# A change to a kernel

A Trainium2 kernel in raw Bass. Each change is traced through the code before it is run; then its result is given, and at the end why.

## The inputs

From the reference program:

~~~python
kernel_name = 'mk_recurrent_d1_jaxref_r8_2f67fb'
~~~

The reference program's inputs, by name, type and shape:

~~~text
L0_attn_x: float32 [4, 512, 128]
L0_attn_W_dkv: float32 [128, 32]
L0_attn_W_uk: float32 [32, 512]
L0_attn_W_uv: float32 [32, 512]
L0_attn_W_dq: float32 [128, 64]
L0_attn_W_uq: float32 [64, 512]
L0_attn_W_qr: float32 [64, 256]
L0_attn_W_kr: float32 [128, 32]
L0_attn_W_out: float32 [512, 128]
L0_attn_idx_wq: float32 [128, 256]
L0_attn_idx_wk: float32 [128, 64]
L0_attn_idx_w: float32 [4]
L0_attn_raw_delta: float32 [16]
L0_ffn_wqkv: float32 [2, 128, 1536]
L0_ffn_q_scale: float32 [2, 64]
L0_ffn_k_scale: float32 [2, 64]
L0_ffn_wo: float32 [2, 512, 128]
L0_ffn_ln_g: float32 [2, 128]
L0_ffn_ln_b: float32 [2, 128]
L0_ffn_w1: float32 [2, 128, 682]
L0_ffn_b1: float32 [2, 682]
L0_ffn_w2: float32 [2, 341, 128]
L0_ffn_b2: float32 [2, 128]
~~~

## The kernel

This version passes the check below. Parts that the changes do not touch are left out, as marked.

~~~python
from contextlib import ExitStack
import numpy as np
import concourse.bass as bass
from concourse import mybir
B, L, D = 4, 512, 128
P = 128
TILES = L // P
WIN = 64
NW_T = P // WIN
CKV, CQ, ROPE, HALF = 32, 64, 32, 16
HEADS, DH = 8, 64
IDX_HEADS = 4
TOPK = 96
FAR = TOPK - WIN
# ... lines 15 to 18 left out
PAIRS = HEADS // 2
SLOTS = 2 * WIN
SCALE = float((DH + ROPE) ** -0.5)
NEG = -1.0e30
RB = 8
GR = P // 32
class Columns:
    def __init__(self):
        self.at, self.n = {}, 0
    def add(self, name, width):
# ... lines 29 to 115 left out
class Region:
    def __init__(self, full):
        self.full, self.jobs, self.read = full, {}, None
    def start(self, pe, job, read, count):
        assert job not in self.jobs, job
        self.jobs[job] = len(self.jobs) + 1
# ... lines 122 to 125 left out
        self.jobs[job] = len(self.jobs) + 1
    def nth(self, job):
        return self.jobs[job]
class Signals:
    def __init__(self, sem):
# ... lines 131 to 171 left out
        self.keys_zeroed = sem("keys_zeroed")
        self.ckvs_ready = sem("ckvs_ready")
        self.qc_ready = sem("qc_ready")
# ... lines 175 to 179 left out
        self.qb_ready = sem("qb_ready")
# ... lines 181 to 188 left out
        self.idx_loaded0 = sem("idx_loaded0")
        self.idx_loaded1 = sem("idx_loaded1")
# ... lines 191 to 195 left out
        self.far_ready = sem("far_ready")
        self.vfar_ready = sem("vfar_ready")
        self.joined = sem("joined")
        self.jmax_ready = sem("jmax_ready")
        self.bias_ready = sem("bias_ready")
        self.jprob_ready = sem("jprob_ready")
        self.jrecip_ready = sem("jrecip_ready")
        self.jnormed = sem("jnormed")
        self.jpT_ready = sem("jpT_ready")
        self.blocks_ready = sem("blocks_ready")
# ... lines 206 to 212 stand in the diff
        self.w_full = sem("w_full")
        self.u_full = sem("u_full")
        self.regions = [self.x_full, self.y_full, self.z_full, self.w_full, self.u_full]
class Core:
    pass
def project(nc, b, k, scope):
    F, U32 = mybir.dt.float32, mybir.dt.uint32
    ALU, ACT, AX = mybir.AluOpType, mybir.ActivationFunctionType, mybir.AxisListType
    a, C, W = k.sems, k.C, k.W
    def sb(name, shape, dt=F):
        return k.sb(name, shape, dt, scope)
# ... lines 224 to 238 left out
    nmax, nbias = sb("nmax", [P, TILES, HEADS]), sb("nbias", [P, TILES, HEADS])
    rsum, rrec = sb("rsum", [P, TILES, HEADS]), sb("rrec", [P, TILES, HEADS])
# ... lines 241 to 245 left out
    rX, rY, rZ = Region(a.x_full), Region(a.y_full), Region(a.z_full)
    rW, rU = Region(a.w_full), Region(a.u_full)
# ... lines 248 to 254 left out
    def tile(i):
        return slice(i * P, (i + 1) * P)
    K, Q = 0, 1
    with nc.Block() as block:
        @block.tensor
        def _(pe):
            mm = nc.tensor.matmul
# ... lines 262 to 268 left out
            mm(k.Y[:, 0, :], W("idxk2"), k.xnT[:, WIN:], start=True, stop=True).then_inc(rY.full, 1)
# ... lines 270 to 272 left out
            last.then_inc(rX.full, 1)
# ... lines 274 to 302 left out
            def spread_k(l, c):
# ... lines 304 to 308 left out
                last.then_inc(rW.full, 1)
# ... lines 310 to 316 left out
            def scores(l, i):
                reg, r = pair(i)
                r.start(pe, f"s{l}.{i}", a.masked_ready, TILES * l + i + 1)
                for h in range(HEADS):
                    for w in range(NW_T):
                        t0 = i * P + w * WIN
# ... lines 323 to 331 left out
            def weigh_values(l, i):
# ... lines 333 to 339 left out
                last.then_inc(rW.full, 1)
            for l in range(LAYERS):
# ... lines 342 to 352 left out
                pe.wait_ge(a.k_ready, PAIRS * (l + 1))
# ... lines 354 to 372 left out
                mm(k.X[:, 0, :], C("mean_ones"), hT[:, WIN:], start=True, stop=True).then_inc(rX.full, 1)
                rY.start(pe, f"var{l}", a.lnh_ready, l + 1)
                pe.wait_ge(a.sqh_ready, l + 1)
                mm(k.Y[:, 0, :], C("mean_ones"), sq[:, 0, :], start=True, stop=True).then_inc(rY.full, 1)
# ... lines 377 to 414 left out
        def _(act):
# ... lines 416 to 451 left out
            def exps(l, i):
                act.wait_ge(a.nbias_ready, TILES * l + i + 1)
                for h in range(HEADS):
                    last = op(S[:, i, h, :], S[:, i, h, :], ACT.Exp, bias=nbias[:, i, h:h + 1],
                              scale=rnorm[:, Q, h // 2, i, h % 2:h % 2 + 1], accum_out=rsum[:, i, h:h + 1])
                last.then_inc(a.prob_ready, 1)
# ... lines 458 to 465 left out
            for l in range(LAYERS):
# ... lines 467 to 487 left out
                op(rn[:, :], lnr[:, :], ACT.Exp, scale=-0.5).then_inc(a.rstdh_ready, 1)
                act.wait_ge(a.hn_ready, l + 1)
                op(hng[:, :], hn[:, :], ACT.Identity, bias=W("lnb", l, 1), scale=W("lng", l, 1)).then_inc(a.hng_ready, 1)
                for j, (off, n) in enumerate(HCH):
                    reg, r = pair(j)
                    act.wait_ge(r.full, r.nth(f"up{l}.{j}"))
                    if j >= 2:
                        act.wait_ge(a.hid_ready, 3 * l + j - 1)
                    op(gl[0:n, j % 2, :], reg[0:n, 0, :], ACT.Gelu, bias=W("b1g", 3 * l + j, 1, rows=n)).then_inc(a.gelu_ready, 1)
# ... lines 497 to 499 left out
        def _(dve):
            ve = nc.vector
            step = [0]
            def link(ins):
                step[0] += 1
                ins.then_inc(a.dve_step, 1)
                dve.wait_ge(a.dve_step, step[0])
# ... lines 507 to 515 left out
            for i in range(TILES):
                ve.tensor_scalar(xn[:, i, :], k.x_in[:, i, :], mv[:, i, 0:1], rstd[:, i:i + 1], ALU.subtract,
                                 ALU.mult).then_inc(a.xn_ready, 1)
# ... lines 519 to 545 left out
            def shift_tokens(src, off):
                link(ve.tensor_copy(hT[0:64, WIN:], src[0:64, off:off + L]))
                ve.tensor_copy(hT[64:128, WIN:], src[64:128, off - 1:off - 1 + L]).then_inc(a.hT_ready, 1)
            def parts(l, n):
# ... lines 550 to 552 left out
                dve.wait_ge(r.full, r.nth(f"qk{l}.{n}"))
# ... lines 554 to 558 left out
                ve.scalar_tensor_tensor(pa[:, n % 2, :], reg[:, 0, :], W("qks", 4 * l + 2 * (1 - which), 1), C(cos),
                                        ALU.mult, ALU.mult).then_inc(a.parts_ready, 1)
            def inverse_norms(l, which):
# ... lines 562 to 564 left out
                if which == Q:
                    ve.reciprocal(r, r).then_inc(a.rn_ready, 1)
# ... lines 567 to 571 left out
            def norm_k(l, c):
                dve.wait_ge(a.ab_ready, 8 * l + c + 1)
                dve.wait_ge(rW.full, rW.nth(f"rk{l}.{c}"))
                link(ve.tensor_tensor(kZ[half(0), c, 0, WIN:], ab[half(0), c, :], k.Wb[half(0), :], ALU.mult))
                ve.tensor_tensor(kZ[half(1), c, 1, WIN:], ab[half(1), c, :], k.Wb[half(1), :], ALU.mult).then_inc(a.k_ready, 1)
            def mask_max(l, i):
                reg, r = pair(i)
                dve.wait_ge(r.full, r.nth(f"s{l}.{i}"))
                ve.tensor_tensor(S[:, i, :, :], reg.rearrange("p a (h s) -> p (a h) s", h=4),
                                 C("mask_f0" if i == 0 else "mask_f").unsqueeze(1).broadcast_to([P, HEADS, SLOTS]),
                                 ALU.add).then_inc(a.masked_ready, 1)
                dve.wait_ge(a.masked_ready, TILES * l + i + 1)
                ve.tensor_reduce(nmax[:, i, :], S[:, i, :, :], AX.X, ALU.max, negate=True).then_inc(a.max_ready, 1)
                dve.wait_ge(a.max_ready, TILES * l + i + 1)
                ve.tensor_tensor(nbias[:, i, :].rearrange("p (c e) -> p c e", e=2),
                                 nmax[:, i, :].rearrange("p (c e) -> p c e", e=2), rnorm[:, Q, :, i, :],
                                 ALU.mult).then_inc(a.nbias_ready, 1)
            def recips(l, i):
                dve.wait_ge(a.prob_ready, TILES * l + i + 1)
                ve.reciprocal(rrec[:, i, :], rsum[:, i, :]).then_inc(a.recip_ready, 1)
            def copy_o(l, i):
                dve.wait_ge(rW.full, rW.nth(f"o{l}.{i}"))
                ve.tensor_copy(oT[:, :, tile(i)], k.Wb.rearrange("p (c t) -> p c t", c=PAIRS)).then_inc(a.o_ready, 1)
            x, off = k.xnT, WIN
            dve.wait_ge(a.xnT_ready, 1)
            for l in range(LAYERS):
# ... lines 598 to 630 left out
                dve.wait_ge(rU.full, rU.nth(f"wo{l}"))
                ve.tensor_tensor(x1[:, 1:], k.Ub, x[:, off:off + L], ALU.add).then_inc(a.x1_ready, 1)
                dve.wait_ge(a.x1_ready, l + 1)
                shift_tokens(x1, 1)
                dve.wait_ge(rX.full, rX.nth(f"mean{l}"))
                ve.tensor_tensor(hc[:, :], hT[:, WIN:], k.X[:, 0, :], ALU.subtract).then_inc(a.hc_ready, 1)
# ... lines 637 to 639 left out
                ve.tensor_tensor(hn[:, :], hc[:, :], rn[:, :], ALU.mult).then_inc(a.hn_ready, 1)
                for j, (o, n) in enumerate(HCH):
                    reg, r = pair(j)
                    dve.wait_ge(r.full, r.nth(f"up{l}.{j}"))
                    dve.wait_ge(a.gelu_ready, 3 * l + j + 1)
                    ve.scalar_tensor_tensor(hid[0:n, j, :], reg[0:n, 1, :], W("b1a", 3 * l + j, 1, rows=n),
                                            gl[0:n, j % 2, :], ALU.add, ALU.mult).then_inc(a.hid_ready, 1)
                dve.wait_ge(rU.full, rU.nth(f"down{l}"))
                ve.scalar_tensor_tensor(x2[:, 1:], k.Ub, W("b2", l, 1), x1[:, 1:], ALU.add, ALU.add).then_inc(a.x2_ready, 1)
                dve.wait_ge(a.x2_ready, l + 1)
                x, off = x2, 1
def latents(nc, b, k, scope):
    F, BF = mybir.dt.float32, mybir.dt.bfloat16
    ALU, ACT = mybir.AluOpType, mybir.ActivationFunctionType
# ... lines 654 to 660 stand in the diff
    qa, krot = sb("qa", [P, 2, L]), sb("krot", [P, L])
    q3s = sb("q3s", [P, 2, 2, 3, L], BF)
    rest = sb("rest", [P, 2, FAR * 32])
    rX, rY, rZ, rW = Region(a.x_full), Region(a.y_full), Region(a.z_full), Region(a.w_full)
    rU = Region(a.u_full)
    SOFT = ("kr", "qr0", "qr1")
    def tile(i):
        return slice(i * P, (i + 1) * P)
    def soft_region(n):
        return (k.X, rX) if n % 2 == 0 else (k.Y, rY)
    def rank_region(j):
        return (k.Y, rY) if j % 2 == 0 else (k.X, rX)
    def xr_parts(j):
# ... lines 674 to 680 stand in the diff
        if s == 0:
            return rest[:, 0, 0:TILES * 32].rearrange("p (i d) -> p i d", d=32)
        if s <= TILES:
            return rest[:, s % 2, :].rearrange("p (r d) -> p r d", d=32)
        return rest[:, s % 2, 0:L]
    with nc.Block() as block:
        @block.tensor
        def _(pe):
            mm = nc.tensor.matmul
# ... lines 690 to 692 left out
            mm(k.X[:, 1, :], W("kr4p"), xnT, start=True, stop=True).then_inc(rX.full, 1)
            rZ.start(pe, "ckv", a.cq_ready, 1)
            mm(k.Z[0:CQ, 1, :], W("dq"), xnT, start=True, stop=True)
            mm(k.Z[:, 0, :], W("dkv4"), xnT, start=True, stop=True).then_inc(rZ.full, 1)
# ... lines 697 to 702 left out
            last.then_inc(rW.full, 1)
            pe.wait_ge(a.cq_ready, 1)
            for c in range(2):
# ... lines 706 to 708 left out
                mm(reg[:, 1, :], W("qrp", c * P, P, rows=CQ), cqT[:, :], start=True, stop=True).then_inc(r.full, 1)
            rU.start(pe, "qc0", a.qc_ready, 1)
            mm(k.Ub, k.m1[:, 0:P], cqT[:, :], start=True, stop=True).then_inc(rU.full, 1)
            rU.start(pe, "qc1", a.qc_ready, 2)
            mm(k.Ub, k.m1[:, P:2 * P], cqT[:, :], start=True, stop=True).then_inc(rU.full, 1)
            pe.wait_ge(a.soft_ready, 1)
            for j in range(TILES):
# ... lines 716 to 722 stand in the diff
        def _(act):
            op = nc.scalar.activation
            def softplus_log(n):
                reg, r = soft_region(n)
                act.wait_ge(r.full, r.nth(SOFT[n]))
# ... lines 728 to 731 left out
                op(mag[:, :, :], mag[:, :, :], ACT.Exp, scale=-1.0).then_inc(a.expn_ready, 1)
                act.wait_ge(a.expn_ready, n + 1)
                op(mag[:, :, :], mag[:, :, :], ACT.Ln, bias=1.0).then_inc(a.log_ready, 1)
            def hi(s):
                if s == 0:
                    act.wait_ge(a.ckvs_ready, 1)
                elif s <= TILES:
                    reg, r = rank_region(s - 1)
                    act.wait_ge(r.full, r.nth(f"xr{s - 1}"))
                elif s <= TILES + 2:
                    act.wait_ge(a.qc_ready, s - TILES)
                else:
                    act.wait_ge(a.qa_ready, s - TILES - 2)
                op(jobs[s][1][0], jobs[s][0], ACT.Copy).then_inc(a.hi_ready, 1)
            def mid(s):
                act.wait_ge(a.rest_ready, s + 1)
                op(jobs[s][1][1], rest_of(s), ACT.Copy).then_inc(a.mid_ready, 1)
# ... lines 749 to 763 stand in the diff
                mid(s - 1)
            mid(len(jobs) - 1)
        @block.gpsimd
        def _(pool):
            tt = nc.gpsimd.tensor_tensor
            for c in range(2):
                pool.wait_ge(a.soft_ready, c + 2)
# ... lines 771 to 777 stand in the diff
            ve = nc.vector
            step = [0]
            def link(ins):
                step[0] += 1
                ins.then_inc(a.l_step, 1)
                dve.wait_ge(a.l_step, step[0])
            def softplus(n):
                reg, r = soft_region(n)
                dve.wait_ge(a.log_ready, n + 1)
                ve.scalar_tensor_tensor(soft[:, n, :, :], reg, 0.0, mag[:, :, :], ALU.max,
                                        ALU.add).then_inc(a.soft_ready, 1)
                dve.wait_ge(a.soft_ready, n + 1)
            def rotate(dst, n, done):
                link(ve.tensor_tensor(prod[:, 0, :], soft[:, n, 0, :], C("tab_a_c"), ALU.mult))
                link(ve.tensor_tensor(prod[:, 1, :], soft[:, n, 1, :], C("tab_a_s"), ALU.mult))
                ve.tensor_tensor(dst, prod[:, 0, :], prod[:, 1, :], ALU.add).then_inc(done, 1)
            def take_hi(s):
                dve.wait_ge(a.hi_ready, s + 1)
                if s >= 2:
                    dve.wait_ge(a.lo_ready, s - 1)
                ve.tensor_tensor(rest_of(s), jobs[s][0], jobs[s][1][0], ALU.subtract).then_inc(a.rest_ready, 1)
# ... lines 799 to 812 stand in the diff
            rotate(qa[:, 0, :], 1, a.qa_ready)
            softplus(2)
            rotate(qa[:, 1, :], 2, a.qa_ready)
# ... lines 816 to 824 left out
        def _(sp):
            sp.wait_ge(a.lo_ready, len(jobs))
            for kind in range(2):
                for c in range(2):
                    sp.dma_start(k.q_scratch[kind, :, c * P:(c + 1) * P, :].rearrange("q p t -> p q t"),
                                 q3s[:, kind, c, :, :]).then_inc(a.q3_stored, 16)
            sp.wait_ge(a.q3_stored, 64)
def attend(nc, b, k, scope):
    F, BF, FH = mybir.dt.float32, mybir.dt.bfloat16, mybir.dt.float16
    ALU, ACT, AX = mybir.AluOpType, mybir.ActivationFunctionType, mybir.AxisListType
    a, C, W = k.sems, k.C, k.W
    def sb(name, shape, dt=F):
        return k.sb(name, shape, dt, scope)
    QTR = FAR // RB
    NF = TILES * QTR
# ... lines 840 to 853 stand in the diff
    fT, o_sb = sb("fT", [P, P]), sb("o_sb", [P, 2, D])
    rX, rY, rZ, rW = Region(a.x_full), Region(a.y_full), Region(a.z_full), Region(a.w_full)
    O2 = k.PS[:, 6:8, :]
    def tile(i):
        return slice(i * P, (i + 1) * P)
    def quad_region(o):
        return (k.Y, rY) if o % 2 == 0 else (k.Z, rZ)
    with nc.Block() as block:
        @block.tensor
        def _(pe):
            mm = nc.tensor.matmul
            def fetch(n):
                i, q = n // QTR, n % QTR
                pe.wait_ge(a.onehot_ready, n + 1)
                rZ.start(pe, f"gc{n}", a.kc_ready, n + 1)
                for e in range(2):
                    for j in range(i + 1):
                        last = mm(k.Z[0:96, e, :], k.CX[:, j, :], onehot[:, n % 2, j, e * 512:(e + 1) * 512],
                                  start=(j == 0), stop=(j == i))
                last.then_inc(rZ.full, 1)
                rY.start(pe, f"gr{n}", a.kr_far_ready, n + 1)
                for r in range(RB):
                    for j in range(i + 1):
                        last = mm(k.Y[0:96, r // 4, (r % 4) * P:(r % 4 + 1) * P], k.XR[:, j, q * RB + r, :],
                                  onehot[:, n % 2, j, r * P:(r + 1) * P], start=(j == 0), stop=(j == i))
                last.then_inc(rY.full, 1)
            def local_scores(i):
                rX.start(pe, f"ls{i}", a.lmasked, i + 1)
                for h in range(HEADS):
                    c, s0 = h // 4, (h % 4) * P
# ... lines 884 to 891 stand in the diff
                r.start(pe, f"fs{i}.{o}", a.far_ready, OCT * i + o + 1)
                if o == 0:
                    pe.wait_ge(a.kc_ready, QTR * (i + 1))
                    pe.wait_ge(a.kr_far_ready, QTR * (i + 1))
# ... lines 896 to 904 stand in the diff
                pe.wait_ge(a.jnormed, i + 1)
                for h in range(HEADS):
                    last = nc.tensor.transpose(k.X[:, h // 4, (h % 4) * P:(h % 4 + 1) * P], SC[:, i % 2, h, 0:SLOTS], C("ident"))
                last.then_inc(rX.full, 1)
            def weigh(i):
                rW.start(pe, f"pv{i}", a.oT_ready, i + 1)
                pe.wait_ge(a.jpT_ready, i + 1)
                pe.wait_ge(a.blocks_ready, i + 1)
                for e in range(2):
                    for w in range(NW_T):
                        mm(O2[0:CKV, e, :].rearrange("p (t g h) -> p t g h", g=GR, h=HEADS)[:, :, 2 * w:2 * w + 2, :],
                           k.ckvS[:, i, w, :],
# ... lines 917 to 923 stand in the diff
            def project_out(i):
                rX.start(pe, f"so{i}", a.fT_ready, i + 1)
                pe.wait_ge(a.oT_ready, i + 1)
                heads = OT[:, :, :].rearrange("p a (t g h) -> p h g (a t)", g=GR, h=HEADS)
                for h in range(HEADS):
# ... lines 929 to 953 stand in the diff
                                     k.q_scratch[kind, :, :, tile(i)].rearrange("q (c d) t -> d (q c) t", d=32)
                                     ).then_inc(a.q3_loaded, 16)
            def load_idx(n):
                i, q = n // QTR, n % QTR
                if n >= 2:
# ... lines 959 to 1018 stand in the diff
                ins.then_inc(a.d_step, 1)
                dve.wait_ge(a.d_step, step[0])
            def one_hots(n):
                i = n // QTR
                dve.wait_ge(loads[n % 2], 16 * (n // 2 + 1))
                for j in range(i + 1):
# ... lines 1025 to 1073 stand in the diff
                    dve.wait_ge(a.oT_ready, i)
                for g in range(GR):
# ... lines 1076 to 1087 stand in the diff
    cc, rr, ww, ss = layout()
    top = ExitStack()
    with top:
        def sb(name, shape, dt=F, ctx=top):
            return ctx.enter_context(nc.sbuf_tensor(name, shape, dt))
        def sem(name):
# ... lines 1094 to 1103 stand in the diff
        idx_h = sb("idx_h", [P, TILES, 32], FH)
        def C(name, rows=P):
            return consts[0:rows, cc.at[name][0]:cc.at[name][1]]
        def W(name, lo=0, width=None, r0=0, rows=P):
            s = ww.at[name][0] + lo
            return wts[r0:r0 + rows, s:(ww.at[name][1] if width is None else s + width)]
        PS = top.enter_context(nc.psum_tensor("PS", [P, 8, 512], F))
# ... lines 1111 to 1117 stand in the diff
            def S(name, lo, width):
                s = ss.at[name][0] + lo
                return setw[0:64, s:s + width]
            with nc.Block() as block:
                @block.sync
                def _(sp):
# ... lines 1124 to 1130 stand in the diff
                    for h in range(HEADS):
                        nc.tensor.matmul(PS[0:CQ, 0, h * CKV:(h + 1) * CKV], S("uqT", h * CQ, CQ),
                                         S("ukT", h * CKV, CKV), start=True, stop=True)
                        nc.tensor.matmul(PS[0:CKV, 2 + h // 4, (h % 4) * D:(h % 4 + 1) * D],
                                         S("uvT", h * CKV, CKV), S("out", h * D, D),
                                         start=True, stop=True).then_inc(setup_pe, 1)
                @block.scalar
                def _(act):
                    act.wait_ge(loaded, 64)
                    nc.scalar.activation(sig[:, 0:1], W("delta"), ACT.Sigmoid).then_inc(setup_act, 1)
                    act.wait_ge(setup_act, 1)
                    nc.scalar.activation(sig[:, 1:2], sig[:, 0:1], ACT.Sin, bias=C("negpi"),
                                         scale=float(2 * np.pi)).then_inc(setup_act, 1)
                    nc.scalar.activation(sig[:, 2:3], sig[:, 0:1], ACT.Sin, scale=float(np.pi)).then_inc(setup_act, 1)
                @block.vector
                def _(dve):
                    n = [0]
                    def link(ins):
                        n[0] += 1
                        ins.then_inc(setup_dve, 1)
                        dve.wait_ge(setup_dve, n[0])
                    dve.wait_ge(loaded, 64)
                    link(nc.vector.memset(xnT[:, 0:WIN], 0.0))
                    link(nc.vector.tensor_copy(istack[:, :], C("istack", 96)))
# ... lines 1155 to 1157 left out
                    link(nc.vector.tensor_tensor(sig[:, 5:6], sig[:, 1:2], C("sgn"), ALU.mult))
                    link(nc.vector.tensor_scalar(sig[:, 6:7], sig[:, 5:6], -1.0, None, ALU.mult))
                    cosd, sins, neg_sins = sig[:, 4:5], sig[:, 5:6], sig[:, 6:7]
                    for tab in ("tab_a", "tab_b"):
                        tc, ts = C(tab + "_c"), C(tab + "_s")
                        link(nc.vector.tensor_scalar(tmp_t[:, :], tc, sins, None, ALU.mult))
# ... lines 1164 to 1175 stand in the diff
        k.x_in, k.xnT, k.gate, k.idx_h, k.istack, k.m1, k.mo, k.rot_tab = x_in, xnT, gate, idx_h, istack, m1, mo, rot_tab
        k.x_d, k.out_d, k.scratch, k.q_scratch = x_d, out_d, scratch, q_scratch
        every = []
        def loop_sem(name):
# ... lines 1180 to 1185 left out
                nc.gpsimd.sem_clear(s)
            nc.all_engine_barrier()
        with nc.Fori(0, B) as b:
            with ExitStack() as scope:
# ... lines 1190 to 1197 stand in the diff
                    latents(nc, b, k, scope)
                clear_regions()
                with ExitStack() as scope:
                    attend(nc, b, k, scope)
# ... lines 1202 to 1205 left out
def kernel(**inputs):
# ... lines 1207 to 1212 left out
    consts, rots = constants()
    def rows(m, n=P):
# ... lines 1215 to 1258 left out
~~~

## The check

Each version is built for the chip and then run in the instruction-level simulator with its race detector on. The run must end, and the outputs must be finite and agree with the reference within bounds. A version can fail by a data race, a semaphore race, a deadlock, NaN or inf, wrong values, a read of memory that it has not written, or a refusal by the build. The simulator fills memory that was never written with NaN and refuses most reads of bytes that still belong to an earlier tile. The race detector takes semaphore waits and drains, with what follows from them, as order. Queue order serves between TensorE's matmuls and transposes, except in the row-tile case below; on another engine it does not order a compute instruction's write after an earlier compute instruction's read, whatever the distance. It also counts as data races, when nothing orders them, two engines on one PSUM bank and 32-partition quadrant, reads included; two matmuls from different row tiles of one tiling mode into one bank and quadrant; and two Pool instructions in which different Q7 cores both read or both write the same 16 partitions, the cores being counted from each operand's start partition. A wait on an engine's compute instruction covers its earlier compute instructions. Most reads of SBUF or PSUM bytes last written under another tensor's name are refused, padding included.

## Change 1, to the kernel above

~~~diff
--- before.py
+++ after.py
@@ -206,7 +206,8 @@
         self.oT_ready = sem("oT_ready")
         self.fT_ready = sem("fT_ready")
         self.out_ready = sem("out_ready")
-        self.out_stored = sem("out_stored")
+        self.out_stored0 = sem("out_stored0")
+        self.out_stored1 = sem("out_stored1")
         self.x_full = sem("x_full")
         self.y_full = sem("y_full")
         self.z_full = sem("z_full")
@@ -654,7 +655,7 @@
     a, C, W = k.sems, k.C, k.W
     def sb(name, shape, dt=F):
         return k.sb(name, shape, dt, scope)
-    cqT = sb("cqT", [CQ, L])
+    cqT, qcT = sb("cqT", [CQ, L]), sb("qcT", [P, 2, L])
     mag, soft = sb("mag", [P, 2, L]), sb("soft", [P, 3, 2, L])
     prod = sb("prod", [P, 2, L])
     pprod = sb("pprod", [P, 2, L])
@@ -674,7 +675,7 @@
         return [k.XR[:, j, :, 32 * q:32 * q + 32] for q in range(3)]
     jobs = [(k.ckvS[:, :, 1, :], [k.CX[:, :, 32 * q:32 * q + 32] for q in range(3)], "r i d")]
     jobs += [(rank_region(j)[0].rearrange("p a (r d) -> p (a r) d", d=32), xr_parts(j), None) for j in range(TILES)]
-    jobs += [(k.qcT[:, c, :], [q3s[:, 0, c, q, :] for q in range(3)], None) for c in range(2)]
+    jobs += [(qcT[:, c, :], [q3s[:, 0, c, q, :] for q in range(3)], None) for c in range(2)]
     jobs += [(qa[:, c, :], [q3s[:, 1, c, q, :] for q in range(3)], None) for c in range(2)]
     def rest_of(s):
         src = jobs[s][0]
@@ -716,7 +717,7 @@
                 reg, r = rank_region(j)
                 r.start(pe, f"xr{j}", a.rest_ready, j + 2)
                 for e in range(2):
-                    last = mm(reg[:, e, :], soft[0:32, 0, 0, tile(j)], k.rot_tab[:, e * 512:(e + 1) * 512],
+                    last = mm(reg[:, e, :], soft[32:64, 0, 0, tile(j)], k.rot_tab[:, e * 512:(e + 1) * 512],
                               start=True, stop=True)
                 last.then_inc(r.full, 1)
         @block.scalar
@@ -749,15 +750,17 @@
             softplus_log(0)
             act.wait_ge(rZ.full, rZ.nth("ckv"))
             act.wait_ge(a.keys_zeroed, 1)
-            for g in range(GR):
-                rows = slice(32 * g, 32 * g + 32)
-                op(k.key_c[rows, g, WIN:], k.Z[rows, 0, :], ACT.Copy)
+            for e in range(2):
+                rows = slice(32 * e, 32 * e + 32)
+                op(k.key[rows, e, WIN:], k.Z[rows, 0, :], ACT.Copy)
             op(cqT[:, :], k.Z[0:CQ, 1, :], ACT.Copy).then_inc(a.cq_ready, 1)
             softplus_log(1)
             softplus_log(2)
             for c in range(2):
                 act.wait_ge(rU.full, rU.nth(f"qc{c}"))
-                op(k.qcT[:, c, :], k.Ub, ACT.Copy).then_inc(a.qc_ready, 1)
+                for e in range(2):
+                    op(k.q_loc[0:64, 2 * c + e, :], k.PS[64 * e:64 * e + 64, 7, :], ACT.Copy)
+                op(qcT[:, c, :], k.Ub, ACT.Copy).then_inc(a.qc_ready, 1)
             hi(0)
             for s in range(1, len(jobs)):
                 hi(s)
@@ -771,7 +774,10 @@
                 tt(pprod[:, 0, :], soft[:, c + 1, 0, :], C("tab_b_c"), ALU.mult).then_inc(a.pool_prod, 1)
                 tt(pprod[:, 1, :], soft[:, c + 1, 1, :], C("tab_b_s"), ALU.mult).then_inc(a.pool_prod, 1)
                 pool.wait_ge(a.pool_prod, 2 * c + 2)
-                tt(k.qrB[:, c, :], pprod[:, 0, :], pprod[:, 1, :], ALU.add).then_inc(a.qb_ready, 1)
+                for e in range(2):
+                    rows = slice(64 * e, 64 * e + 64)
+                    last = tt(k.q_loc[64:128, 2 * c + e, :], pprod[rows, 0, :], pprod[rows, 1, :], ALU.add)
+                last.then_inc(a.qb_ready, 1)
                 pool.wait_ge(a.qb_ready, c + 1)
         @block.vector
         def _(dve):
@@ -799,14 +805,14 @@
             def lo(s):
                 dve.wait_ge(a.mid_ready, s + 1)
                 ve.tensor_tensor(jobs[s][1][2], rest_of(s), jobs[s][1][1], ALU.subtract).then_inc(a.lo_ready, 1)
-            link(ve.memset(k.key_r[:, :, :], 0.0))
-            ve.memset(k.key_c[:, :, :], 0.0).then_inc(a.keys_zeroed, 1)
+            ve.memset(k.key[:, :, :], 0.0).then_inc(a.keys_zeroed, 1)
+            dve.wait_ge(a.keys_zeroed, 1)
             softplus(0)
             rotate(krot[:, :], 0, a.krT_ready)
             dve.wait_ge(a.krT_ready, 1)
-            for g in range(GR):
-                rows = slice(32 * g, 32 * g + 32)
-                link(ve.tensor_copy(k.key_r[rows, g, WIN:], krot[rows, :]))
+            for e in range(2):
+                rows = slice(64 + 32 * e, 64 + 32 * e + 32)
+                link(ve.tensor_copy(k.key[rows, e, WIN:], krot[rows, :]))
             dve.wait_ge(rW.full, rW.nth("ckvs"))
             ve.tensor_copy(k.ckvS[:, :, :, :], k.Wb[:, 0:TILES * NW_T * 32].rearrange("p (i w d) -> p i w d", w=NW_T, d=32)).then_inc(a.ckvs_ready, 1)
             softplus(1)
@@ -840,14 +846,14 @@
     OCT = 4
     idxb = sb("idxb", [P, 2, RB * P], FH)
     onehot = sb("onehot", [P, 2, TILES, RB * P], BF)
-    KC, KR = sb("KC", [96, 32, P], BF), sb("KR", [96, 32, P], BF)
+    KC, KR = sb("KC", [96, 2, 32, P], BF), sb("KR", [96, 2, 32, P], BF)
     q3 = sb("q3", [96, 2, 24, P], BF)
-    V = sb("V", [P, 32, CKV])
+    V = sb("V", [P, 2, 32, CKV])
     J = SLOTS + FAR
     SC = sb("SC", [P, 2, HEADS, J])
     SN = sb("SN", [P, HEADS, 32])
-    nmax, bias = sb("jmax", [P, HEADS]), sb("jbias", [P, HEADS])
-    rsum, rrec = sb("jsum", [P, HEADS]), sb("jrec", [P, HEADS])
+    nmax, bias = sb("jmax", [P, 2, HEADS]), sb("jbias", [P, 2, HEADS])
+    rsum, rrec = sb("jsum", [P, 2, HEADS]), sb("jrec", [P, 2, HEADS])
     PT, PN = sb("PT", [P, HEADS, P]), sb("PN", [P, HEADS, 32])
     PB = sb("PB", [P, 32, GR, HEADS])
     OT = sb("OT", [CKV, 2, 512])
@@ -884,8 +890,7 @@
                     for w in range(NW_T):
                         t0 = i * P + w * WIN
                         out = k.X[64 * w:64 * w + 64, c, s0:s0 + P]
-                        mm(out, k.qcT[:, c, t0:t0 + WIN], k.key_c[:, h % 4, t0:t0 + SLOTS], start=True, stop=False)
-                        last = mm(out, k.qrB[:, c, t0:t0 + WIN], k.key_r[:, h % 4, t0:t0 + SLOTS], start=False, stop=True)
+                        last = mm(out, k.q_loc[:, h // 2, t0:t0 + WIN], k.key[:, h % 2, t0:t0 + SLOTS], start=True, stop=True)
                 last.then_inc(rX.full, 1)
             def far_scores(i, o):
                 reg, r = quad_region(o)
@@ -896,9 +901,9 @@
                     pe.wait_ge(a.q3_loaded, 96 * (i + 1))
                 for q in range(8):
                     t, out = 8 * o + q, reg[:, q // 4, (q % 4) * P:(q % 4 + 1) * P]
-                    mm(out[:, 96:P], KC[:, t, :], k.istack[:, :], start=True, stop=True)
-                    mm(out[:, 0:96], KC[:, t, :], q3[:, 0, :, t::32], start=True, stop=False)
-                    last = mm(out[:, 0:96], KR[:, t, :], q3[:, 1, :, t::32], start=False, stop=True)
+                    mm(out[:, 96:P], KC[:, i % 2, t, :], k.istack[:, :], start=True, stop=True)
+                    mm(out[:, 0:96], KC[:, i % 2, t, :], q3[:, 0, :, t::32], start=True, stop=False)
+                    last = mm(out[:, 0:96], KR[:, i % 2, t, :], q3[:, 1, :, t::32], start=False, stop=True)
                 last.then_inc(r.full, 1)
             def probs_T(i):
                 rX.start(pe, f"lt{i}", a.jpT_ready, i + 1)
@@ -917,7 +922,7 @@
                            PT[:, :, :].rearrange("p h (g t) -> p t g h", g=GR)[:, 16 * e:16 * e + 16, 2 * w:2 * w + 2, :],
                            start=(w == 0), stop=False, skip_group_check=True)
                     for t in range(16 * e, 16 * e + 16):
-                        last = mm(O2[0:CKV, e, (t % 16) * 32:(t % 16 + 1) * 32], V[:, t, :],
+                        last = mm(O2[0:CKV, e, (t % 16) * 32:(t % 16 + 1) * 32], V[:, i % 2, t, :],
                                   PB[:, t, :, :].rearrange("p g h -> p (g h)"), start=False, stop=True,
                                   skip_group_check=True)
                 last.then_inc(rW.full, 1)
@@ -929,25 +934,47 @@
                     last = mm(k.X[:, 0, 0:P], k.mo[:, h * D:(h + 1) * D], heads[:, h, :, :],
                               start=(h == 0), stop=(h == HEADS - 1))
                 last.then_inc(rX.full, 1)
+            def turn_back(i):
                 rX.start(pe, f"fin{i}", a.out_ready, i + 1)
                 pe.wait_ge(a.fT_ready, i + 1)
                 nc.tensor.transpose(k.X[:, 1, 0:P], fT[:, :], C("ident")).then_inc(rX.full, 1)
             for n in range(QTR):
                 fetch(n)
+            local_scores(0)
             for i in range(TILES):
-                local_scores(i)
-                for o in range(OCT):
-                    far_scores(i, o)
+                nxt = QTR * (i + 1)
+                far_scores(i, 0)
                 if i + 1 < TILES:
-                    for n in range(QTR * (i + 1), QTR * (i + 2)):
-                        fetch(n)
-                probs_T(i)
-                weigh(i)
-                project_out(i)
+                    fetch(nxt)
+                far_scores(i, 1)
+                if i + 1 < TILES:
+                    fetch(nxt + 1)
+                if i:
+                    probs_T(i - 1)
+                far_scores(i, 2)
+                if i + 1 < TILES:
+                    fetch(nxt + 2)
+                if i:
+                    weigh(i - 1)
+                far_scores(i, 3)
+                if i:
+                    project_out(i - 1)
+                if i + 1 < TILES:
+                    fetch(nxt + 3)
+                if i:
+                    turn_back(i - 1)
+                if i + 1 < TILES:
+                    local_scores(i + 1)
+            probs_T(TILES - 1)
+            weigh(TILES - 1)
+            project_out(TILES - 1)
+            turn_back(TILES - 1)
         @block.sync
         def _(sp):
-            loads = (a.idx_loaded0, a.idx_loaded1)
+            loads, stores = (a.idx_loaded0, a.idx_loaded1), (a.out_stored0, a.out_stored1)
             def load_q3(i):
+                if i:
+                    sp.wait_ge(a.far_ready, OCT * i)
                 for kind in range(2):
                     for part in range(3):
                         sp.dma_start(q3[32 * part:32 * part + 32, kind, :, :],
@@ -959,60 +986,75 @@
                     sp.wait_ge(a.onehot_ready, n - 1)
                 sp.dma_start(idxb[:, n % 2, :].rearrange("p (r t) -> p r t", r=RB),
                              k.scratch[q * RB:(q + 1) * RB, tile(i)].partition_broadcast(P)).then_inc(loads[n % 2], 16)
+            def store(i):
+                sp.wait_ge(a.out_ready, i + 1)
+                sp.dma_start(k.out_d[bass.ds(b, 1), tile(i), :].rearrange("a p d -> (a p) d"), o_sb[:, i % 2, :]).then_inc(stores[i % 2], 16)
             load_idx(0)
             load_idx(1)
             load_q3(0)
             for n in range(2, QTR + 2):
                 load_idx(n)
             for i in range(TILES):
+                for n in range(QTR * (i + 1) + 2, min(QTR * (i + 2) + 2, NF)):
+                    load_idx(n)
                 if i + 1 < TILES:
-                    sp.wait_ge(a.far_ready, OCT * (i + 1))
                     load_q3(i + 1)
-                    for n in range(QTR * (i + 1) + 2, min(QTR * (i + 2) + 2, NF)):
-                        load_idx(n)
-                sp.wait_ge(a.out_ready, i + 1)
-                sp.dma_start(k.out_d[bass.ds(b, 1), tile(i), :].rearrange("a p d -> (a p) d"), o_sb[:, i % 2, :]).then_inc(a.out_stored, 16)
-            sp.wait_ge(a.out_stored, 16 * TILES)
+                if i:
+                    store(i - 1)
+            store(TILES - 1)
+            sp.wait_ge(a.out_stored0, 16 * TILES // 2)
+            sp.wait_ge(a.out_stored1, 16 * TILES // 2)
         @block.gpsimd
         def _(pool):
             for i in range(TILES):
                 pool.wait_ge(a.jrecip_ready, i + 1)
                 nc.gpsimd.tensor_tensor(SC[:, i % 2, :, :], SC[:, i % 2, :, :],
-                                        rrec[:, :].unsqueeze(2).broadcast_to([P, HEADS, J]), ALU.mult).then_inc(a.jnormed, 1)
+                                        rrec[:, i % 2, :].unsqueeze(2).broadcast_to([P, HEADS, J]), ALU.mult).then_inc(a.jnormed, 1)
         @block.scalar
         def _(act):
             op = nc.scalar.activation
             def keep_content(n):
-                q = n % QTR
+                i, q = n // QTR, n % QTR
                 act.wait_ge(rZ.full, rZ.nth(f"gc{n}"))
-                op(KC[:, :, :].rearrange("p t (g r) -> p r g t", g=GR)[:, q * RB:(q + 1) * RB, :, :],
+                op(KC[:, i % 2, :, :].rearrange("p t (g r) -> p r g t", g=GR)[:, q * RB:(q + 1) * RB, :, :],
                    k.Z[0:96, :, :].rearrange("p a (r g t) -> p (a r) g t", g=GR, t=32), ACT.Copy).then_inc(a.kc_ready, 1)
+            def keep_values(i, o):
+                reg, r = quad_region(o)
+                act.wait_ge(r.full, r.nth(f"fs{i}.{o}"))
+                if o == 0 and i >= 2:
+                    act.wait_ge(rW.full, rW.nth(f"pv{i - 2}"))
+                op(V[:, i % 2, 8 * o:8 * o + 8, :], reg.rearrange("p a (q c) -> p (a q) c", c=P)[:, :, 96:P],
+                   ACT.Copy).then_inc(a.vfar_ready, 1)
+            def exps(i):
+                act.wait_ge(a.bias_ready, i + 1)
+                for h in range(HEADS):
+                    last = op(SC[:, i % 2, h, :], SC[:, i % 2, h, :], ACT.Exp, bias=bias[:, i % 2, h:h + 1], scale=SCALE,
+                              accum_out=rsum[:, i % 2, h:h + 1])
+                last.then_inc(a.jprob_ready, 1)
+            def copy_PT(i):
+                act.wait_ge(rX.full, rX.nth(f"lt{i}"))
+                op(PT[:, :, :], k.X.rearrange("p a (h t) -> p (a h) t", h=4), ACT.Copy).then_inc(a.jpT_ready, 1)
+            def copy_OT(i):
+                act.wait_ge(rW.full, rW.nth(f"pv{i}"))
+                op(OT[:, :, :], O2[0:CKV, :, :], ACT.Copy).then_inc(a.oT_ready, 1)
             for n in range(QTR):
                 keep_content(n)
             for i in range(TILES):
                 for o in range(OCT):
-                    reg, r = quad_region(o)
-                    act.wait_ge(r.full, r.nth(f"fs{i}.{o}"))
-                    if o == 0 and i:
-                        act.wait_ge(a.oT_ready, i)
-                    op(V[:, 8 * o:8 * o + 8, :], reg.rearrange("p a (q c) -> p (a q) c", c=P)[:, :, 96:P],
-                       ACT.Copy).then_inc(a.vfar_ready, 1)
-                act.wait_ge(a.bias_ready, i + 1)
-                for h in range(HEADS):
-                    last = op(SC[:, i % 2, h, :], SC[:, i % 2, h, :], ACT.Exp, bias=bias[:, h:h + 1], scale=SCALE,
-                              accum_out=rsum[:, h:h + 1])
-                last.then_inc(a.jprob_ready, 1)
-                if i + 1 < TILES:
-                    for n in range(QTR * (i + 1), QTR * (i + 2)):
-                        keep_content(n)
-                act.wait_ge(rX.full, rX.nth(f"lt{i}"))
-                op(PT[:, :, :], k.X.rearrange("p a (h t) -> p (a h) t", h=4), ACT.Copy).then_inc(a.jpT_ready, 1)
-                act.wait_ge(rW.full, rW.nth(f"pv{i}"))
-                op(OT[:, :, :], O2[0:CKV, :, :], ACT.Copy).then_inc(a.oT_ready, 1)
+                    keep_values(i, o)
+                    if i + 1 < TILES:
+                        keep_content(QTR * (i + 1) + o)
+                    if i and o == 1:
+                        copy_PT(i - 1)
+                    if i and o == 2:
+                        copy_OT(i - 1)
+                exps(i)
+            copy_PT(TILES - 1)
+            copy_OT(TILES - 1)
         @block.vector
         def _(dve):
             ve = nc.vector
-            loads = (a.idx_loaded0, a.idx_loaded1)
+            loads, stores = (a.idx_loaded0, a.idx_loaded1), (a.out_stored0, a.out_stored1)
             step = [0]
             def link(ins):
                 step[0] += 1
@@ -1025,49 +1067,37 @@
                     last = ve.tensor_scalar(onehot[:, n % 2, j, :], idxb[:, n % 2, :], C("iota")[:, j:j + 1], None, ALU.is_equal)
                 last.then_inc(a.onehot_ready, 1)
             def keep_rope(n):
-                q = n % QTR
+                i, q = n // QTR, n % QTR
                 dve.wait_ge(rY.full, rY.nth(f"gr{n}"))
-                ve.tensor_copy(KR[:, :, :].rearrange("p t (g r) -> p r g t", g=GR)[:, q * RB:(q + 1) * RB, :, :],
+                ve.tensor_copy(KR[:, i % 2, :, :].rearrange("p t (g r) -> p r g t", g=GR)[:, q * RB:(q + 1) * RB, :, :],
                                k.Y[0:96, :, :].rearrange("p a (r g t) -> p (a r) g t", g=GR, t=32)).then_inc(a.kr_far_ready, 1)
-            link(ve.memset(PB[:, :, :, :], 0.0))
-            one_hots(0)
-            one_hots(1)
-            for n in range(QTR):
-                keep_rope(n)
-                one_hots(n + 2)
-            for i in range(TILES):
+            def mask_local(i):
                 dve.wait_ge(rX.full, rX.nth(f"ls{i}"))
                 ve.tensor_tensor(SC[:, i % 2, :, 0:SLOTS], k.X.rearrange("p a (h s) -> p (a h) s", h=4),
                                  C("mask_a0" if i == 0 else "mask_a").unsqueeze(1).broadcast_to([P, HEADS, SLOTS]),
                                  ALU.add).then_inc(a.lmasked, 1)
-                for o in range(OCT):
-                    reg, r = quad_region(o)
-                    dve.wait_ge(r.full, r.nth(f"fs{i}.{o}"))
-                    dve.wait_ge(a.vfar_ready, OCT * i + o + 1)
-                    for g in range(GR):
-                        part = reg[32 * g:32 * g + 32, :, :].rearrange("p a (q c) -> p (a q) c", c=P)[:, :, 0:96]
-                        part = part.rearrange("p q (k h g) -> p q h k g", k=3, g=GR)[:, :, :, :, g]
-                        last = ve.tensor_reduce(SN[32 * g:32 * g + 32, :, 8 * o:8 * o + 8].rearrange("p h t -> p t h"),
-                                                part, AX.X, ALU.add)
-                    last.then_inc(a.far_ready, 1)
+            def take_scores(i, o):
+                reg, r = quad_region(o)
+                dve.wait_ge(r.full, r.nth(f"fs{i}.{o}"))
+                dve.wait_ge(a.vfar_ready, OCT * i + o + 1)
+                for g in range(GR):
+                    part = reg[32 * g:32 * g + 32, :, :].rearrange("p a (q c) -> p (a q) c", c=P)[:, :, 0:96]
+                    part = part.rearrange("p q (k h g) -> p q h k g", k=3, g=GR)[:, :, :, :, g]
+                    last = ve.tensor_reduce(SN[32 * g:32 * g + 32, :, 8 * o:8 * o + 8].rearrange("p h t -> p t h"),
+                                            part, AX.X, ALU.add)
+                last.then_inc(a.far_ready, 1)
+            def join_max(i):
                 dve.wait_ge(a.far_ready, OCT * (i + 1))
                 ve.transpose(SC[:, i % 2, :, SLOTS:J], SN[:, :, :]).then_inc(a.joined, 1)
                 dve.wait_ge(a.joined, i + 1)
                 dve.wait_ge(a.lmasked, i + 1)
-                ve.tensor_reduce(nmax[:, :], SC[:, i % 2, :, :], AX.X, ALU.max, negate=True).then_inc(a.jmax_ready, 1)
+                ve.tensor_reduce(nmax[:, i % 2, :], SC[:, i % 2, :, :], AX.X, ALU.max, negate=True).then_inc(a.jmax_ready, 1)
                 dve.wait_ge(a.jmax_ready, i + 1)
-                ve.tensor_scalar(bias[:, :], nmax[:, :], SCALE, None, ALU.mult).then_inc(a.bias_ready, 1)
-                nxt = range(QTR * (i + 1), QTR * (i + 2)) if i + 1 < TILES else []
-                for m, n in enumerate(nxt):
-                    keep_rope(n)
-                    if n + 2 < NF:
-                        one_hots(n + 2)
-                    if m == 0:
-                        dve.wait_ge(a.jprob_ready, i + 1)
-                        ve.reciprocal(rrec[:, :], rsum[:, :]).then_inc(a.jrecip_ready, 1)
-                if not nxt:
-                    dve.wait_ge(a.jprob_ready, i + 1)
-                    ve.reciprocal(rrec[:, :], rsum[:, :]).then_inc(a.jrecip_ready, 1)
+                ve.tensor_scalar(bias[:, i % 2, :], nmax[:, i % 2, :], SCALE, None, ALU.mult).then_inc(a.bias_ready, 1)
+            def recips(i):
+                dve.wait_ge(a.jprob_ready, i + 1)
+                ve.reciprocal(rrec[:, i % 2, :], rsum[:, i % 2, :]).then_inc(a.jrecip_ready, 1)
+            def spread_blocks(i):
                 dve.wait_ge(a.jnormed, i + 1)
                 link(ve.transpose(PN[:, :, :], SC[:, i % 2, :, SLOTS:J]))
                 if i:
@@ -1076,12 +1106,44 @@
                     e = slice(32 * g, 32 * g + 32)
                     last = ve.tensor_copy(PB[e, :, g, :], PN[e, :, :].rearrange("p h t -> p t h"))
                 last.then_inc(a.blocks_ready, 1)
+            def gate_out(i):
                 dve.wait_ge(rX.full, rX.nth(f"so{i}"))
                 ve.tensor_tensor(fT[:, :], k.X[:, 0, 0:P], k.gate[:, tile(i)], ALU.mult).then_inc(a.fT_ready, 1)
+            def add_residual(i):
                 dve.wait_ge(rX.full, rX.nth(f"fin{i}"))
                 if i >= 2:
-                    dve.wait_ge(a.out_stored, 16 * (i - 1))
+                    dve.wait_ge(stores[i % 2], 16 * (i // 2))
                 ve.tensor_tensor(o_sb[:, i % 2, :], k.X[:, 1, 0:P], k.x_in[:, i, :], ALU.add).then_inc(a.out_ready, 1)
+            link(ve.memset(PB[:, :, :, :], 0.0))
+            one_hots(0)
+            one_hots(1)
+            for n in range(QTR):
+                keep_rope(n)
+                one_hots(n + 2)
+            mask_local(0)
+            for i in range(TILES):
+                for o in range(OCT):
+                    take_scores(i, o)
+                    if i and o == 3:
+                        gate_out(i - 1)
+                    n = QTR * (i + 1) + o
+                    if n < NF:
+                        keep_rope(n)
+                    if n + 2 < NF:
+                        one_hots(n + 2)
+                    if i and o == 0:
+                        recips(i - 1)
+                    if i and o == 1:
+                        spread_blocks(i - 1)
+                join_max(i)
+                if i:
+                    add_residual(i - 1)
+                if i + 1 < TILES:
+                    mask_local(i + 1)
+            recips(TILES - 1)
+            spread_blocks(TILES - 1)
+            gate_out(TILES - 1)
+            add_residual(TILES - 1)
 def build(nc, x_d, const_d, rot_d, weights_d, setup_d, scratch, q_scratch, out_d):
     F, BF, FH, U32 = mybir.dt.float32, mybir.dt.bfloat16, mybir.dt.float16, mybir.dt.uint32
     ALU, ACT, AX = mybir.AluOpType, mybir.ActivationFunctionType, mybir.AxisListType
@@ -1094,10 +1156,11 @@
             return top.enter_context(nc.semaphore(name))
         consts = sb("consts", [P, cc.n])
         wts = sb("wts", [P, ww.n])
-        rot_tab = sb("rot_tab", [32, FAR * 32])
         istack = sb("istack_bf", [96, 32], BF)
         m1 = sb("m1", [CQ, HEADS * CKV])
-        mo = sb("mo", [CKV, HEADS * D])
+        mo_rot = sb("mo_rot", [2 * CKV, HEADS * D])
+        mo = mo_rot[0:CKV, :]
+        rot_tab = mo_rot[CKV:2 * CKV, :]
         x_in = sb("x_in", [P, TILES, D])
         xnT = sb("xnT", [P, WIN + L])
         gate = sb("gate", [P, L])
@@ -1111,7 +1174,7 @@
         X, Y, Z, Wb, Ub = PS[:, 0:2, :], PS[:, 2:4, :], PS[:, 4:6, :], PS[:, 6, :], PS[:, 7, :]
         loaded, setup_pe, setup_act, setup_dve = (sem(n) for n in ("loaded", "setup_pe", "setup_act", "setup_dve"))
         with ExitStack() as scope:
-            rots = sb("rots", [32, rr.n], F, scope)
+            rots = sb("rots", [2 * CKV, rr.n], F, scope)
             setw = sb("setw", [64, ss.n], F, scope)
             sig = sb("sig", [P, 8], F, scope)
             tmp_t = sb("tmp_t", [P, L], F, scope)
@@ -1124,7 +1187,7 @@
                     sp.dma_start(consts[:, :], const_d).then_inc(loaded, 16)
                     sp.dma_start(wts[:, :], weights_d).then_inc(loaded, 16)
                     sp.dma_start(setw[:, :], setup_d).then_inc(loaded, 16)
-                    sp.dma_start(rots[:, :], rot_d).then_inc(loaded, 16)
+                    sp.dma_start(rots[CKV:, :], rot_d).then_inc(loaded, 16)
                 @block.tensor
                 def _(pe):
                     pe.wait_ge(loaded, 64)
@@ -1164,12 +1227,12 @@
                         link(nc.vector.tensor_scalar(tc, tc, cosd, None, ALU.mult))
                         link(nc.vector.scalar_tensor_tensor(tc, ts, neg_sins, tc, ALU.mult, ALU.add))
                         link(nc.vector.scalar_tensor_tensor(ts, ts, cosd, tmp_t[:, :], ALU.mult, ALU.add))
-                    link(nc.vector.tensor_scalar(rot_tab[:, :], rots[:, 0:FAR * 32], sig[0:32, 4:5], None, ALU.mult))
-                    link(nc.vector.scalar_tensor_tensor(rot_tab[:, :], rots[:, FAR * 32:], sig[0:32, 1:2],
-                                                        rot_tab[:, :], ALU.mult, ALU.add))
+                    link(nc.vector.tensor_scalar(rot_tab, rots[CKV:, 0:FAR * 32], sig[32:64, 4:5], None, ALU.mult))
+                    link(nc.vector.scalar_tensor_tensor(rot_tab, rots[CKV:, FAR * 32:], sig[32:64, 1:2],
+                                                        rot_tab, ALU.mult, ALU.add))
                     dve.wait_ge(setup_pe, HEADS)
                     link(nc.vector.tensor_copy(m1[:, :], PS[0:CQ, 0, 0:HEADS * CKV]))
-                    link(nc.vector.tensor_copy(mo[:, :], PS[0:CKV, 2:4, :].rearrange("p a b -> p (a b)")))
+                    link(nc.vector.tensor_copy(mo, PS[0:CKV, 2:4, :].rearrange("p a b -> p (a b)")))
         nc.all_engine_barrier()
         k = Core()
         k.sb, k.C, k.W, k.PS, k.X, k.Y, k.Z, k.Wb, k.Ub = sb, C, W, PS, X, Y, Z, Wb, Ub
@@ -1190,8 +1253,7 @@
                 project(nc, b, k, scope)
             clear_regions()
             with ExitStack() as kept:
-                k.key_c, k.key_r = sb("key_c", [P, GR, WIN + L], F, kept), sb("key_r", [P, GR, WIN + L], F, kept)
-                k.qcT, k.qrB = sb("qcT", [P, 2, L], F, kept), sb("qrB", [P, 2, L], F, kept)
+                k.q_loc, k.key = sb("q_loc", [P, PAIRS, L], F, kept), sb("key", [P, 2, WIN + L], F, kept)
                 k.CX, k.ckvS = sb("CX", [P, TILES, 96], BF, kept), sb("ckvS", [P, TILES, NW_T, CKV], F, kept)
                 k.XR = sb("XR", [P, TILES, FAR, 96], BF, kept)
                 with ExitStack() as scope:
~~~

### Trace

1. The hunks, in order.
- Signals: `out_stored` becomes `out_stored0` and `out_stored1`.
- latents: a scoped `qcT` feeds the split jobs. The xr matmul takes `soft[32:64, 0, 0, ...]`.
- latents, ACT and Pool: ACT writes `k.key[0:64]`, `k.q_loc[0:64]` and `qcT`; Pool writes `k.q_loc[64:128]`.
- latents, DVE: one memset of `key`, rope rows into `key[64:128]`.
- attend buffers: KC, KR, V, jmax, jbias, jsum and jrec become two slots.
- attend PE: one K=128 matmul per local score; `turn_back` is split off; tile i-1's tail is woven into tile i.
- attend SP, ACT and DVE: reordered to match, stores on two semaphores; Pool only takes `rrec[:, i % 2, :]`.
- build: `mo` and `rot_tab` share `mo_rot`; `rots` moves to partitions 32 to 63; kept tensors shrink.

2. Does the packed local score equal the old two-matmul sum? ACT puts Ub rows 64e..64e+63 into `q_loc[0:64, 2c+e]`, which are heads 4c+2e and the next. Pool puts the same rows of rope into rows 64..127. `key[:, e]` is zero except rows 32e..32e+31 (content) and 64+32e..64+32e+31 (rope). For h=5, slot 2 (c=1, e=0) and key 1 pick rows 32..63 and 96..127, both head 5. The old code used all four row groups of Z, krot and soft as replicas, so the chosen groups carry the same values. The sum agrees.

3. Who writes `key` and `q_loc` first? `ve.memset(k.key[:, :, :], 0.0)` increments `keys_zeroed`; ACT and DVE both wait for 1, and then write disjoint partitions. All four slots of `q_loc` are filled in both halves. The ACT copies into `q_loc` precede the `qcT` copy that increments `qc_ready`, which covers them before Ub is reused. PSUM partition 64 to SBUF partition 0 is a quadrant-aligned 64-row move.

4. Do the Pool halves race between Q7 cores? Counted from operand starts, e=1 has cores 0..3 reading `pprod[64:128]`, written by cores 4..7. The Trainium skill says consecutive Pool instructions are no barrier between cores. Here `pool.wait_ge(a.pool_prod, 2 * c + 2)` stands before, and `pool.wait_ge(a.qb_ready, c + 1)` after, so c=1's full-width instructions are ordered. Between e=0 and e=1 the writes to partitions 64..127 come from cores 0..3 both times.

5. Is the row-32 xr matmul legal? Stationary `soft[32:64]` and moving `mo_rot[32:64]` start on the same partition. xr0 waits through Region.start for the earlier reader of its banks, so 64-row matmuls there have finished. All xr jobs share one row tile. `mo` is read much later at row 0 against `OT` at row 0. `mo_rot` is 1024 columns, matching HEADS*D = FAR*32 = 1024. `rot_tab` is written from `rots[CKV:]` with scalars `sig[32:64]`, all in one quadrant, and both halves are written under the name mo_rot.

6. Does the woven schedule deadlock? First trip: fs0.0 (Y) waits kc 4 and kr 4. fetch(4) needs far_ready 1 for Y, from take_scores(0,0) after keep_values(0,0). fs0.1 (Z) needs kc 5, which ACT gives next. fetch(5) needs far 2; DVE reaches it after keep_rope(4), already available. ls1 needs lmasked 1. join_max(0) gives bias 1, then exps(0), then mask_local(1).

7. Middle trip, i=1. recips(0) follows take(1,0), keep_rope(8) and one_hots(10); jprob 1 is due from exps(0). lt0 waits lmasked 2 and jnormed 1, both upstream. copy_PT(0) precedes keep_values(1,2), and DVE's spread_blocks(0) needs only jnormed. pv0 has jpT 1 and blocks 1. copy_OT(0) precedes keep_values(1,3). so0 is issued before fetch(11), so gate_out(0) before keep_rope(11) is satisfied. ls2 waits out_ready 1, from add_residual(0), which stands before mask_local(2). No cycle.

8. Last trip: i=3 has no fetches; fin2 needs fT 3 from gate_out(2). lt3 waits out_ready 3, from add_residual(2) after join_max(3). The drain of tile 3 runs in dependency order.

9. SP: idx loads 6..9 precede load_q3(1); load 9 waits onehot 8, reached at DVE's (0,1). load_q3(1) waits far 4, then loads 10..13 come, load 13 waiting onehot 12, given at (1,1). load_q3(2) waits far 8, and store(0) waits out_ready 1. Loads 14 and 15 then serve one_hots(14) at (2,0) and one_hots(15) at (2,1). Everything advances.

10. Are the reused buffers safe?
- KC and KR slot 0 is rewritten after gc8/gr8, which PE issues after fs0.3.
- V slot 0 waits on pv0.
- PT: copy_PT(i) follows copy_OT(i-1), which waited pv(i-1). OT: pv(i) follows so(i-1) on PE, so its count covers that read.
- SC: mask_local(2) waits ls2, issued after lt0; DVE's own read in spread_blocks(0) is linked.
- PN: the transpose of spread_blocks(1) comes before its oT wait. Could it overtake the previous copies' reads? gate_out(0) waited so0, and PE had waited blocks_ready 1, so those copies are finished.
- PB: oT_ready i is waited.
- jmax slot 0: its old reader is behind bias 1, exps and jprob 1, waited in recips(0). jrec slot 0 is behind jnormed 1. jsum slot 0 is behind bias 3, after recips(0) on DVE.
- fT: add_residual(i-1) waited fin(i-1). onehot slot n%2: keep_rope(n) waits gr n, covering fetch n.

11. Store semaphores: i=2 waits stores0 at 16 and i=3 waits stores1 at 16. The second store on each is issued only after out_ready 3 or 4, past those waits. The finals wait 16*4//2 = 32 each. The split removes any mixing.

12. PSUM banks: ACT's V read and DVE's take share a bank, but `vfar_ready` orders them. A gc read by ACT lies on Z while DVE reads Y, or is kept apart by far_ready. so and fin use X banks 0 and 1, with fin waiting fT.

13. Space in attend: KC/KR +16384, V +4096, statistics +128, kept −13824, `mo_rot` −4096, net about +2.6 KiB per partition. The widths of consts and wts are unprinted, so the total cannot be formed.

14. The riskiest access is the PN transpose before its oT wait, closed by `dve.wait_ge(rX.full, rX.nth(f"so{i}"))`. No race, cycle or unwritten read was found. The unsummed space is the remaining doubt. The forecast is a pass.

Verdict before the run: it passes the check (chance of passing: 83 in 100).

### Result

The version passed the check.

## Why change 1 passed

A near version failed with a semaphore race:

~~~text
SemaphoreRace: DVE (I-3565) waits for semaphore $182 out_stored >= 32, which can be met by SP (I-3141) (incremented it to 32) and also by SP (I-3147) (incremented it to 48): on hardware the wait may pass after either.
~~~

From that version to this one:

~~~diff
--- before.py
+++ after.py
@@ -207,5 +207,6 @@
         self.fT_ready = sem("fT_ready")
         self.out_ready = sem("out_ready")
-        self.out_stored = sem("out_stored")
+        self.out_stored0 = sem("out_stored0")
+        self.out_stored1 = sem("out_stored1")
         self.x_full = sem("x_full")
         self.y_full = sem("y_full")
@@ -971,5 +972,5 @@
         @block.sync
         def _(sp):
-            loads = (a.idx_loaded0, a.idx_loaded1)
+            loads, stores = (a.idx_loaded0, a.idx_loaded1), (a.out_stored0, a.out_stored1)
             def load_q3(i):
                 if i:
@@ -988,5 +989,5 @@
             def store(i):
                 sp.wait_ge(a.out_ready, i + 1)
-                sp.dma_start(k.out_d[bass.ds(b, 1), tile(i), :].rearrange("a p d -> (a p) d"), o_sb[:, i % 2, :]).then_inc(a.out_stored, 16)
+                sp.dma_start(k.out_d[bass.ds(b, 1), tile(i), :].rearrange("a p d -> (a p) d"), o_sb[:, i % 2, :]).then_inc(stores[i % 2], 16)
             load_idx(0)
             load_idx(1)
@@ -1002,5 +1003,6 @@
                     store(i - 1)
             store(TILES - 1)
-            sp.wait_ge(a.out_stored, 16 * TILES)
+            sp.wait_ge(a.out_stored0, 16 * TILES // 2)
+            sp.wait_ge(a.out_stored1, 16 * TILES // 2)
         @block.gpsimd
         def _(pool):
@@ -1053,5 +1055,5 @@
         def _(dve):
             ve = nc.vector
-            loads = (a.idx_loaded0, a.idx_loaded1)
+            loads, stores = (a.idx_loaded0, a.idx_loaded1), (a.out_stored0, a.out_stored1)
             step = [0]
             def link(ins):
@@ -1111,5 +1113,5 @@
                 dve.wait_ge(rX.full, rX.nth(f"fin{i}"))
                 if i >= 2:
-                    dve.wait_ge(a.out_stored, 16 * (i - 1))
+                    dve.wait_ge(stores[i % 2], 16 * (i // 2))
                 ve.tensor_tensor(o_sb[:, i % 2, :], k.X[:, 1, 0:P], k.x_in[:, i, :], ALU.add).then_inc(a.out_ready, 1)
             link(ve.memset(PB[:, :, :, :], 0.0))
~~~

The riskiest place is the reuse of `o_sb[:, i % 2, :]`. At i=3 DVE must know that store(1) has landed before it overwrites slot 1.

In the near version every store increments `out_stored`, and the wait `16 * (i - 1)` gives 32. DVE raises `out_ready` to 3 in add_residual(2), before that wait. SP may therefore issue store(2) while store(1) is in flight. The message shows this: 32 can be met by I-3141 (to 32) and I-3147 (to 48), likely store(1) and store(2).

Here `stores[i % 2]` and `16 * (i // 2)` make DVE wait on `out_stored1` at 16. Its only other increment, store(3), needs `out_ready` 4, which DVE gives after that wait. The deciding rule, that a wait for the earlier count on one semaphore shared by two DMAs in flight can pass before the earlier DMA has landed, is in the Trainium skill's DMA page, with one semaphore per in-flight slot as its advice, and the message agrees.

The kernel before the change had the same wait. Likely protection there: `load_q3(i + 1)` and index loads were issued between store(1) and store(2), and DVE's work on tile 3 depended on them. The new order issues those loads before store(1). That protection on a chip is doubtful (not run).

The trace in hindsight. The forecast was right. Step 11 decided it: stores0 at 16 for i=2, stores1 at 16 for i=3, the second store on each only after out_ready 3 or 4, and both final waits at 32. It said that the split removes mixing but did not show why one semaphore would fail in the new order. Recounted: the space net of step 13 is 16384+4096+128−13824−4096 = 2688 bytes, and load 9 in step 9 waits onehot 8, given at (0,1). Step 14 ranked the PN transpose as riskiest; its closing line holds. The pass settles step 13's doubt: the tensors fit. Steps 6 to 8 rested partly on the left-out body of `Region.start`.

To carry over. When DMA stores are reordered against loads, check for each wait on a shared DMA semaphore whether a later store can be issued both before that wait passes and before the increments that it counts have landed. If it can, give each buffer slot its own semaphore, as here, or hold the later store back until that wait has passed or those increments have landed.
